# A change to a kernel

A Trainium2 kernel in Tile. Each change is traced through the code before it is run; then its result is given, and at the end why.

## The reference

~~~python
import numpy as np
import jax
import jax.numpy as jnp
def _softmax(x, axis=-1):
    return jax.nn.softmax(x, axis=axis)
def _gelu(x):
    return jax.nn.gelu(x, approximate=True)
def _silu(x):
    return jax.nn.silu(x)
def _sigmoid(x):
    return jax.nn.sigmoid(x)
def _layernorm(x, axis=-1, eps=1e-05):
    m = jnp.mean(x, axis=axis, keepdims=True)
    v = jnp.var(x, axis=axis, keepdims=True)
    return (x - m) / jnp.sqrt(v + eps)
def _scatter_add(tgt, idx, src, axis=0):
    return tgt.at[idx].add(src)
def _segment_sum(src, seg, n):
    return jax.ops.segment_sum(src, seg, n)
kernel_name = 'mk_seq_postln_d1_jaxref_r4_eff9ad'
def setup_inputs(seed: int=0):
    np.random.seed(seed)
    _w = jnp.asarray
    def _L0_attn_setup():
        import jax, jax.numpy as jnp
        import numpy as np
        import math
        def _alibi_slopes(n_heads):
            def pow2(n):
                start = 2 ** (-2 ** (-(math.log2(n) - 3)))
                return [start ** i for i in range(n)]
            if math.log2(n_heads).is_integer():
                slopes = pow2(n_heads)
            else:
                closest = 2 ** math.floor(math.log2(n_heads))
                slopes = pow2(closest) + _alibi_slopes(2 * closest).tolist()[0::2][:n_heads - closest]
            return np.asarray(slopes, dtype=np.float32)
        key = jax.random.key(seed)
        ks = jax.random.split(key, 4)
        B, L, D = (2, 512, 256)
        s = 1.0 / math.sqrt(D)
        return {'x': jax.random.normal(ks[0], (B, L, D), jnp.float32), 'Wqkv': jax.random.normal(ks[1], (D, 3 * D), jnp.float32) * s, 'bqkv': jnp.zeros((3 * D,), jnp.float32), 'Wout': jax.random.normal(ks[2], (D, D), jnp.float32) * s, 'bout': jnp.zeros((D,), jnp.float32)}
    _L0_attn_in = _L0_attn_setup()
    def _L0_ffn_setup():
        import math
        import jax, jax.numpy as jnp
        import numpy as np
        NUM_EXPERTS = 8
        TOP_K = 2
        CAPACITY_FACTOR = 1.0
        B, S, H, I = (4, 512, 256, 1024)
        key = jax.random.key(seed)
        k_x, k_rw, k_wi, k_wo = jax.random.split(key, 4)
        x = jax.random.normal(k_x, (B, S, H), dtype=jnp.float32)
        lim = math.sqrt(6.0 / (H + NUM_EXPERTS))
        router_w = jax.random.uniform(k_rw, (NUM_EXPERTS, H), minval=-lim, maxval=lim, dtype=jnp.float32)
        router_b = jnp.zeros((NUM_EXPERTS,), dtype=jnp.float32)
        experts_inter = jax.random.normal(k_wi, (NUM_EXPERTS - 1, H, I), dtype=jnp.float32) / math.sqrt(H)
        experts_out = jax.random.normal(k_wo, (NUM_EXPERTS - 1, I, H), dtype=jnp.float32) / math.sqrt(I)
        return {'x': x, 'router_w': router_w, 'router_b': router_b, 'experts_inter': experts_inter, 'experts_out': experts_out}
    _L0_ffn_in = _L0_ffn_setup()
    _d = {'L0_attn_x': _L0_attn_in['x'], 'L0_attn_Wqkv': _L0_attn_in['Wqkv'], 'L0_attn_bqkv': _L0_attn_in['bqkv'], 'L0_attn_Wout': _L0_attn_in['Wout'], 'L0_attn_bout': _L0_attn_in['bout'], 'L0_ffn_router_w': _L0_ffn_in['router_w'], 'L0_ffn_router_b': _L0_ffn_in['router_b'], 'L0_ffn_experts_inter': _L0_ffn_in['experts_inter'], 'L0_ffn_experts_out': _L0_ffn_in['experts_out']}
    _x0 = _d['L0_attn_x']
    _d['L0_attn_x'] = jax.random.normal(jax.random.fold_in(jax.random.key(seed), 1), (2, 2048, 256), dtype=_x0.dtype)
    del _x0
    return _d
def reference(L0_attn_x, L0_attn_Wqkv, L0_attn_bqkv, L0_attn_Wout, L0_attn_bout, L0_ffn_router_w, L0_ffn_router_b, L0_ffn_experts_inter, L0_ffn_experts_out):
    def _L0_attn_ref(x, Wqkv, bqkv, Wout, bout):
        import jax, jax.numpy as jnp
        import numpy as np
        import math
        def _alibi_slopes(n_heads):
            def pow2(n):
                start = 2 ** (-2 ** (-(math.log2(n) - 3)))
                return [start ** i for i in range(n)]
            if math.log2(n_heads).is_integer():
                slopes = pow2(n_heads)
            else:
                closest = 2 ** math.floor(math.log2(n_heads))
                slopes = pow2(closest) + _alibi_slopes(2 * closest).tolist()[0::2][:n_heads - closest]
            return np.asarray(slopes, dtype=np.float32)
        n_heads = 16
        B, L, D = x.shape
        head_dim = D // n_heads
        qkv = (x @ Wqkv + bqkv).reshape(B, L, 3, n_heads, head_dim)
        q, k, v = (qkv[:, :, 0], qkv[:, :, 1], qkv[:, :, 2])
        scores = jnp.einsum('bqhd,bkhd->bhqk', q, k) / math.sqrt(head_dim)
        pos = jnp.arange(L)
        bias = -jnp.abs(pos[None, :] - pos[:, None]).astype(jnp.float32)
        slopes = jnp.asarray(_alibi_slopes(n_heads))
        scores = scores + slopes[None, :, None, None] * bias[None, None]
        probs = jax.nn.softmax(scores, axis=-1)
        out = jnp.einsum('bhqk,bkhd->bqhd', probs, v).reshape(B, L, D)
        return out @ Wout + bout
    def _L0_ffn_ref(x, router_w, router_b, experts_inter, experts_out):
        import math
        import jax, jax.numpy as jnp
        import numpy as np
        NUM_EXPERTS = 8
        TOP_K = 2
        CAPACITY_FACTOR = 1.0
        B, S, H, I = (4, 512, 256, 1024)
        batch, seq, hidden = x.shape
        n_exp = router_w.shape[0]
        n_tok = batch * seq
        cap = math.ceil(n_tok / n_exp * CAPACITY_FACTOR)
        logits = jnp.einsum('bsh,eh->bse', x, router_w) + router_b
        weights_flat = jax.nn.softmax(logits, axis=-1).reshape(n_tok, n_exp)
        x_flat = x.reshape(n_tok, hidden)
        topk_vals, topk_idx = jax.lax.top_k(weights_flat, TOP_K)
        rows = jnp.arange(n_tok)[:, None]
        topk_flat = jnp.zeros_like(weights_flat).at[rows, topk_idx].set(topk_vals)
        routing_mask = (topk_flat > 0).astype(jnp.int32)
        noop_w = topk_flat[:, -1]
        noop_mask = routing_mask[:, -1].astype(x.dtype)
        expert_w = topk_flat[:, :-1]
        expert_mask = routing_mask[:, :-1]
        sorted_indices = jnp.argsort(-expert_mask, axis=0)[:cap]
        sorted_mask = jnp.take_along_axis(expert_mask, sorted_indices, axis=0)
        used_idx = (sorted_indices * sorted_mask).reshape(-1)
        inputs = x_flat[used_idx] * sorted_mask.reshape(-1).astype(x.dtype)[:, None]
        inputs = inputs.reshape(cap, n_exp - 1, hidden)
        in_w = jnp.take_along_axis(expert_w, sorted_indices, axis=0)
        h = jax.nn.relu(jnp.einsum('ceh,ehi->cei', inputs, experts_inter))
        out = jnp.einsum('cei,eih->ceh', h, experts_out) * in_w[..., None]
        combined = jnp.zeros_like(x_flat).at[used_idx].add(out.reshape(-1, hidden))
        combined = combined + x_flat * (noop_w * noop_mask)[:, None]
        return combined.reshape(batch, seq, hidden)
    x = L0_attn_x
    x = _layernorm(x + _L0_attn_ref(x, L0_attn_Wqkv, L0_attn_bqkv, L0_attn_Wout, L0_attn_bout), axis=-1)
    x = _layernorm(x + _L0_ffn_ref(x, L0_ffn_router_w, L0_ffn_router_b, L0_ffn_experts_inter, L0_ffn_experts_out), axis=-1)
    return x
_drawn_inputs = setup_inputs
def setup_inputs(seed=0):
    import zlib
    import numpy as np
    out = dict(_drawn_inputs(seed))
    spreads = {'L0_attn_bqkv': (0.0, 0.1), 'L0_attn_bout': (0.0, 0.1), 'L0_ffn_router_b': (0.0, 0.1)}
    factors = {}
    for name, (base, spread) in spreads.items():
        noise = np.random.default_rng([zlib.crc32(name.encode()), seed]).standard_normal(out[name].shape)
        drawn = base * np.exp(spread * noise) if base else spread * noise
        out[name] = jnp.asarray(drawn.astype(out[name].dtype))
    for name, factor in factors.items():
        out[name] = (out[name] * factor).astype(out[name].dtype)
    return out
~~~

## The kernel

This version passes the check below. Parts that the changes do not touch are left out, as marked.

~~~python
import math
from contextlib import ExitStack
import numpy as np
import concourse.bass as bass
import concourse.tile as tile
from concourse import mybir
from concourse._compat import with_exitstack
from concourse.bass_types import dram_disjoint_views
from concourse.bass_types import dram_disjoint_views
F32 = mybir.dt.float32
F32R = mybir.dt.float32r
I32 = mybir.dt.int32
U32 = mybir.dt.uint32
AF = mybir.ActivationFunctionType
ALU = mybir.AluOpType
AX = mybir.AxisListType
P = 128
B, L, D = 2, 2048, 256
H, HD = 16, 16
G = 4
HG = H // G
NT = B * L // P
TB = L // P
QB = 512
NQB = L // QB
NE, CAP, FF = 7, 512, 1024
NX = NE + 1
NSLOT = NE * CAP
NTOK = B * L
ROW = D + NE + 1
EPS = 1e-5
SMALL_SCORE, SMALL_V, ZERO_EXP, SHIFT = 20.0, 1e6, 104.0, 40.0
# ... lines 33 to 36 left out
def shape_constants():
# ... lines 38 to 41 left out
    for n in range(NQB):
        lo, hi = n * QB, (n + 1) * QB
        inside, before, behind = (pos >= lo) & (pos < hi), pos < lo, pos >= hi
# ... lines 45 to 52 left out
    for g in range(G):
        for j in range(HG):
            kscale[32 * j + 16, g] = 1
            kscale[32 * j + 17 : 32 * j + 32, g] = 4 * slopes[g * HG + j]
    p = np.arange(P)
    dist = -np.abs(128 * np.arange(4)[None, :, None] + p[:, None, None] - np.arange(QB)[None, None, :])
    heads = np.zeros((P, 32), np.float32)
    for j in range(HG):
        heads[32 * j : 32 * j + HD, j] = 1
    s = slopes.astype(np.float64)
    col = np.arange(NE_COLS) - E_ZERO
    c_e = np.exp(SHIFT - s[:, None, None] * np.abs(col[None, None, :] - p[None, :, None]))
    tb, ta = np.arange(12, 0, -1), np.arange(12)
    fb = np.exp(SHIFT - s * (P * tb[None, :, None] - p[:, None, None]))
    fa = np.exp(SHIFT - s * (P * ta[None, :, None] + p[:, None, None]))
    row = np.repeat(s.reshape(G, HG), 32, axis=1)[:, :, None]
    ql = np.arange(QB)[None, None, :]
    c_fq = np.stack([np.exp(-row * ql), np.exp(-row * (QB - ql))], axis=2)
    small = np.concatenate(
        [
# ... lines 73 to 77 left out
            np.tile(NX - np.arange(NX), (P, 1)),
            np.tile(CAP * np.arange(NX), (P, 1)),
            np.tile(np.arange(NX) < NE, (P, 1)),
            (NSLOT + p)[:, None],
            np.tile(P * np.arange(8), (P, 1)),
            P * np.arange(NT)[None, :] + p[:, None],
        ],
        axis=1,
    ).astype(np.float32)
    return {
        "c_q": np.tile(q1, (HG, 1)),
# ... lines 89 to 102 stand in the diff
    const = ctx.enter_context(tc.tile_pool(name="const", bufs=1))
    small = ctx.enter_context(tc.tile_pool(name="small", bufs=2))
    ps_st = ctx.enter_context(tc.tile_pool(name="ps_st", bufs=3, space=bass.MemoryType.PSUM))
    ps_acc = ctx.enter_context(tc.tile_pool(name="ps_acc", bufs=2, space=bass.MemoryType.PSUM))
    dram = ctx.enter_context(tc.tile_pool(name="dram", bufs=1, space=bass.MemoryType.DRAM))
    xbuf = dram.tile([NSLOT + 8 * P, ROW], F32, name="xbuf")
    xbuf_by = dram_disjoint_views(xbuf[:, :], 8)
    abuf = dram.tile([NTOK, D], F32, name="abuf")
    abuf_by = dram_disjoint_views(abuf[:, :], CAP // P)
    qd = [[[dram.tile([8, 2, HD, QB], F32, name=f"qd_{b}_{m}_{i}") for i in range(NQB)] for m in range(2)] for b in range(B)]
    kd = [[[dram.tile([8, 2, HD, 2, QB], F32, name=f"kd_{b}_{m}_{i}") for i in range(NQB)] for m in range(2)] for b in range(B)]
    vd = [[dram.tile([P, 4, D], F32, name=f"vd_{b}_{i}") for i in range(NQB)] for b in range(B)]
    def st_tile(name):
        return ps_st.tile([P, 2, QB], F32, tag="st", name=name)
# ... lines 117 to 123 stand in the diff
    p_xr = ctx.enter_context(tc.tile_pool(name="p_xr", bufs=1))
    pctx = ExitStack()
    p_x = pctx.enter_context(tc.tile_pool(name="p_x", bufs=2, side="right"))
    p_s = pctx.enter_context(tc.tile_pool(name="p_s", bufs=2, side="right"))
    p_s1 = pctx.enter_context(tc.tile_pool(name="p_s1", bufs=1, side="right"))
    actx = ExitStack()
    p_k = actx.enter_context(tc.tile_pool(name="p_k", bufs=3))
    p_q = actx.enter_context(tc.tile_pool(name="p_q", bufs=2))
    p_v = actx.enter_context(tc.tile_pool(name="p_v", bufs=2))
    p_e = actx.enter_context(tc.tile_pool(name="p_e", bufs=1))
    p_pr = actx.enter_context(tc.tile_pool(name="p_pr", bufs=6))
    p_t = actx.enter_context(tc.tile_pool(name="p_t", bufs=1))
    p_pair = actx.enter_context(tc.tile_pool(name="p_pair", bufs=4))
    def load_x(b, i):
# ... lines 138 to 158 stand in the diff
        nc.sync.dma_start(out=fk_sb, in_=c_fk)
        nc.sync.dma_start(out=cs, in_=c_small)
        nc.sync.dma_start(out=rb_sb, in_=rb.partition_broadcast(P))
        nc.sync.dma_start(out=rw_sb, in_=rw.rearrange("(c p) e -> p c e", p=P))
    def load_residual(i):
        xs = x_all[:, 4 * i : 4 * i + 4, 0:D]
        nc.sync.dma_start(out=xs, in_=xv[:, 4 * i : 4 * i + 4, :])
        nc.gpsimd.tensor_tensor(xs, xs, bo_sb.unsqueeze(1).to_broadcast([P, 4, D]), ALU.add)
# ... lines 167 to 179 stand in the diff
        at += n
        return cs[:, at - n : at]
    ident, ones, before = part(P), part(P), part(P)
    part(32 + G)
    rank, first_slot, computes = part(NX), part(NX), part(NX)
    spare, spare_of = part(1), part(8)
    token = part(NT)
    keep_w = const.tile([P, NT], F32, name="keep_w")
    base = const.tile([P, 5, NX], F32, name="base")
    bad = const.tile([1, 2], F32, name="bad")
    n2 = const.tile([P, B, 2, 2, NQB], F32, name="n2")
    vm = const.tile([P, B, NQB, 2], F32, name="vm")
    def rstd(var, n, name):
        nv = small.tile([P, n], F32, tag=f"nv{n}", name=f"nv_{name}")
        s0 = small.tile([P, n], F32, tag=f"s0{n}", name=f"s0_{name}")
        r0 = small.tile([P, n], F32, tag=f"r0{n}", name=f"r0_{name}")
# ... lines 196 to 200 left out
        for _ in range(3):
# ... lines 202 to 208 left out
    def project_qk(b, m, i, xb, queue=nc.sync):
        n0 = f"{b}_{m}_{i}"
        hi = p_s.tile([P, 2, QB], F32R, tag="hi", name=f"hi_{n0}")
        lo = p_s.tile([P, 2, QB], F32R, tag="lo", name=f"lo_{n0}")
        for a, dst in ((1, kd), (0, qd)):
            ps = st_tile(f"qk_{n0}_{a}")
            for c in range(2):
                nc.tensor.matmul(
# ... lines 217 to 223 stand in the diff
                    queue.dma_start(out=to, in_=half[:, a, :].bitcast(F32))
            yield 2
        sq = p_s1.tile([P, 2, QB], F32, tag="sq", name=f"sq_{n0}")
        hf = hi.bitcast(F32)
        nc.gpsimd.tensor_tensor(sq, hf, hf, ALU.mult)
        yield 6
        ps = st_tile(f"nrm_{n0}")
        for a in range(2):
            for c in range(4):
                nc.tensor.matmul(
                    ps[32 * c : 32 * c + 32, 0, a * P : (a + 1) * P],
                    blk,
                    sq[:, a, c * P : (c + 1) * P],
                    start=True,
                    stop=True,
                )
        nc.vector.tensor_reduce(
            n2[:, b, m, :, i], ps[:, 0, 0 : 2 * P].rearrange("p (a t) -> p a t", a=2), AX.X, ALU.max
        )
    def project_v(b, i, xb, keep=None, queue=nc.sync):
        vs = p_s.tile([P, 4, D], F32, tag="vs", name=f"vs_{b}_{i}")
        for h in range(2):
            ps = st_tile(f"v_{b}_{i}_{h}")
            for u in range(2):
                for c in range(2):
                    t = 2 * h + u
                    nc.tensor.matmul(
                        ps[:, 0, u * D : (u + 1) * D],
                        xb[:, c, t * P : (t + 1) * P],
                        wv_sb[:, c, :],
                        start=(c == 0),
# ... lines 255 to 269 stand in the diff
            keep(vs)
    def project_all(b):
        xb = load_x(b, 0)
        for i in range(NQB):
            xb_next = load_x(b, i + 1) if i + 1 < NQB else None
            yield 1
            for m in range(2):
                yield from project_qk(b, m, i, xb)
                yield 2
            yield from project_v(b, i, xb)
            yield 2
            xb = xb_next
    def find_flag():
        mx = small.tile([P, 2, B, 2], F32, tag="mx", name="mx")
        top = small.tile([P, 1], F32, tag="mxt", name="mxt")
        for a in range(2):
            nc.vector.tensor_reduce(mx[:, a, :, :], n2[:, :, :, a, :], AX.X, ALU.max)
        nc.vector.tensor_reduce(top, vm.rearrange("p b i h -> p (b i h)"), AX.X, ALU.max)
        yield 4
        ps = st_tile("flag_s")
        for a in range(2):
            nc.tensor.transpose(ps[0:4, a, 0:P], mx[:, a, :, :].rearrange("p b m -> p (b m)"), ident)
        nc.tensor.transpose(ps[0:1, 0, P : 2 * P], top, ident)
        by_head = small.tile([4, 2, 32], F32, tag="mxh", name="mxh")
        nc.vector.tensor_reduce(by_head, ps[0:4, :, 0:P].rearrange("p a (c h) -> p a h c", c=4), AX.X, ALU.max)
        nc.vector.tensor_tensor(by_head[:, 0, :], by_head[:, 0, :], by_head[:, 1, :], ALU.mult)
        high = small.tile([4, 1], F32, tag="mx4", name="mx4")
        nc.vector.tensor_reduce(high, by_head[:, 0, :], AX.X, ALU.max)
# ... lines 298 to 304 stand in the diff
        nc.vector.tensor_reduce(two[:, 1:2], ps[0:1, 0, 0:4], AX.X, ALU.max)
        one = small.tile([1, 1], F32, tag="one", name="one")
        nc.vector.tensor_reduce(one, two, AX.X, ALU.max)
        nc.vector.tensor_scalar(bad[:, 0:1], one, 1.0, None, ALU.is_gt)
    def reach(g, hp):
        return int((2 * SMALL_SCORE + ZERO_EXP) / slopes[4 * g + 2 * hp + 1]) + 1
    def pieces(g, hp, n):
        r = reach(g, hp)
# ... lines 313 to 315 left out
        if g == 0:
            tiles = [4 * n + 1] + [t for t in range(TB) if t != 4 * n + 1]
            for t in tiles:
# ... lines 319 to 322 left out
                if q0 < q1:
                    found.append(("E", t, q0, q1))
            return found
        for d in range(1, 4 * n + 1):
            q1 = min(QB, up(r - P * (d - 1)))
            if q1 > 0:
                found.append(("B", 4 * n - d, 0, q1))
        partial = [f for f in found if f[3] < QB]
        found = [f for f in found if f[3] == QB]
        after = []
        for d in range(TB - 4 * n - 4):
            q0 = max(0, down(QB + P * d - r))
            if q0 < QB:
                after.append(("A", 4 * n + 4 + d, q0, QB))
# ... lines 337 to 339 left out
    def bins(found):
        made, fill = [[]], 0
        for kind, t, q0, q1 in found:
            if fill and (fill == QB or q1 - q0 == QB and kind != "E"):
                made.append([])
                fill = 0
            while q0 < q1:
                if fill == QB:
                    made.append([])
                    fill = 0
                w = min(q1 - q0, QB - fill)
                made[-1].append((kind, t, q0, q0 + w, fill))
                fill += w
# ... lines 353 to 355 left out
    ready = []
    waiting = []
    def later(gen, wait=0):
        waiting.append([step + wait, gen])
    def pump():
        for w in waiting:
            if w[0] <= step:
                try:
                    wait = next(w[1])
                except StopIteration:
                    waiting.remove(w)
                    return
                if wait is not None:
                    w[0] = step + wait
                    return
    def finish(gen):
        for w in [w for w in waiting if w[1] is gen]:
            waiting.remove(w)
        for _ in gen:
            pass
    def project_out(b, m, n, at_t):
        ps = st_tile(f"o_{b}_{m}_{n}").rearrange("p a (u e) -> p (a u) e", e=D)
        for u in range(4):
            nc.tensor.matmul(ps[:, u, :], at_t[:, u * P : (u + 1) * P], wo_sb[:, m, :], start=True, stop=True)
        xs = x_all[:, b * TB + 4 * n : b * TB + 4 * n + 4, 0:D]
        nc.vector.tensor_tensor(xs, ps, xs, ALU.add)
        if m == 1:
            yield from route(b, n)
        yield 0
    def unit_tiles(b, g):
        ks = [p_k.tile([P, L], F32R, tag="k", name=f"k_{b}_{g}_{hp}") for hp in range(2)]
        return ks, p_v.tile([P, TB, HG * HD], F32, tag="vu", name=f"vu_{b}_{g}")
# ... lines 388 to 394 stand in the diff
    def load_values(b, g, i, vu):
        nc.sync.dma_start(
            out=vu[:, 4 * i : 4 * i + 4, :], in_=vd[b][i][:, :, g * HG * HD : (g + 1) * HG * HD]
        )
    def load_unit(b, g):
        ks, vu = unit_tiles(b, g)
        for i in range(NQB):
            load_keys(b, g, i, ks)
        for i in range(NQB):
            load_values(b, g, i, vu)
# ... lines 405 to 422 stand in the diff
        v4 = vu.rearrange("p t (j d) -> p t j d", j=HG)
        if g == 0:
            nc.gpsimd.tensor_copy(va[:, :, :, 0:HD], v4)
            nc.gpsimd.memset(va[:, :, :, HD:32], 1.0)
            return va
        parts = []
        if n:
            parts.append((0, 4 * n, fk_sb[:, 0, 12 - 4 * n : 12, HG * g : HG * g + HG]))
        if n < NQB - 1:
            parts.append((4 * n + 4, TB, fk_sb[:, 1, 0 : 12 - 4 * n, HG * g : HG * g + HG]))
        for t0, t1, f in parts:
            fb = f.unsqueeze(3).to_broadcast([P, t1 - t0, HG, HD])
            nc.gpsimd.tensor_tensor(va[:, t0:t1, :, 0:HD], v4[:, t0:t1], fb, ALU.mult)
            nc.gpsimd.tensor_copy(va[:, t0:t1, :, HD:32], fb)
        d = slice(4 * n, 4 * n + 4)
        nc.gpsimd.tensor_copy(va[:, d, :, 0:HD], v4[:, d])
        nc.gpsimd.memset(va[:, d, :, HD:32], 1.0)
# ... lines 440 to 442 left out
    def add_values(s):
        blk_, made = s
        n_most = max(len(b_) for _, b_, _ in made)
        for idx in range(n_most):
            for hp, bin_, pr in made:
# ... lines 448 to 450 left out
                for jj in range(2):
                    j = 2 * hp + jj
                    key = (kind, j)
                    blk_["left"][key] -= q1 - q0
                    nc.tensor.matmul(
                        blk_["acc"](kind)[32 * j : 32 * j + 32, q0:q1],
                        blk_["va"][:, t, j, :],
                        pr[:, jj, c0 : c0 + q1 - q0],
# ... lines 459 to 465 left out
    def block(b, g, n, ks, va, e_t, f_t, q_t):
# ... lines 467 to 470 left out
        for hp in range(2):
# ... lines 472 to 512 left out
        for i in range(max(len(p_) for p_ in packed)):
            made = []
            for hp in range(2):
# ... lines 516 to 530 left out
                pr = p_pr.tile([P, 2, QB], F32, tag="pr", name=f"pr_{n0}_{i}_{hp}")
# ... lines 532 to 544 left out
    def route(b, n):
        last = (b, n) == (B - 1, NQB - 1)
# ... lines 547 to 561 left out
        ps = st_tile(f"rt_{n0}")
# ... lines 563 to 567 left out
        xr = p_xr.tile([P, 4, ROW], F32, tag="xr", name=f"xr_{n0}").rearrange("p u d -> p (u d)")[:, 0 : 2 * QB].rearrange("p (c l) -> p c l", c=2)
# ... lines 569 to 593 left out
        top, tot = thin("top"), thin("tot")
# ... lines 595 to 624 left out
        kept = p_xr.tile([P, 4, ROW], F32, tag="xr", name=f"kept_{n0}")[:, :, 0:D]
# ... lines 626 to 632 left out
        ps = st_tile(f"cnt_{n0}")
# ... lines 634 to 650 left out
        slot_i = p_rt.tile([P, 2, 4], U32, tag="slot", name=f"slot_{n0}")
        for k in range(2):
            nc.vector.tensor_tensor(tmp, hot[k], pos, ALU.mult)
            nc.vector.tensor_reduce(top, tmp, AX.X, ALU.add)
            nc.vector.scalar_tensor_tensor(
                tot, top, 0.0, spare_of[:, 4 * k : 4 * k + 4], ALU.is_ge, ALU.mult
            )
            nc.vector.scalar_tensor_tensor(slot_i[:, k, :], top, spare, tot, ALU.add, ALU.add)
        for u in range(4):
            for k in range(2):
                nc.gpsimd.indirect_dma_start(
                    out=xbuf_by[4 * k + u],
                    out_offset=bass.IndirectOffsetOnAxis(ap=slot_i[:, k, u : u + 1], axis=0),
# ... lines 664 to 666 left out
        if (b, n) == (B - 1, NQB - 2):
            one = small.tile([1, 1], F32, tag="one", name="fill")
            nc.vector.tensor_reduce(one, base[0:1, 0, 0:NE], AX.X, ALU.min)
            nc.vector.tensor_scalar(bad[:, 1:2], one, float(CAP), None, ALU.is_lt)
            nc.vector.tensor_reduce(one, bad, AX.X, ALU.max)
            nc.vector.tensor_scalar(flag, one, 0.0, None, ALU.is_gt)
        routed.append((b, n))
    NC = FF // P
    def load_expert(e):
        w1_sb = p_w.tile([P, 2, FF], F32, tag="w1", name=f"w1_{e}")
        w2_sb = p_w.tile([P, NC, D], F32, tag="w2", name=f"w2_{e}")
        nc.sync.dma_start(out=w1_sb, in_=w1[e].rearrange("(c p) f -> p c f", p=P))
        nc.sync.dma_start(out=w2_sb, in_=w2[e].rearrange("(c p) d -> p c d", p=P))
        return w1_sb, w2_sb
    mctx = ExitStack()
    mctx.enter_context(tc.manual_schedule(engines={mybir.EngineType.PE, mybir.EngineType.Activation}))
    units = [(b, g, range(NQB)) for b in range(B) for g in range(G)]
    units[-3:] = [(1, g, n) for n in (range(NQB - 1), range(NQB - 1, NQB)) for g in (1, 2, 3)]
# ... lines 685 to 737 stand in the diff
        fs = None if f_t is None else (f_t[:, 0, :], f_t[:, 1, :])
# ... lines 739 to 746 stand in the diff
            if g or va is None:
                va = values(b, g, n, vu)
            if n + 1 in blocks:
                q_next = load_q(b, g, n + 1)
            elif u + 1 < len(units):
                nb, ng, nblocks = units[u + 1]
                if (nb, ng) == (0, 2):
                    finish(other_half)
                if (nb, ng) == (1, 0):
                    finish(second)
                nxt = load_unit(nb, ng)
                q_next = load_q(nb, ng, nblocks[0])
            block(b, g, n, ks, va, e_t, fs, q_t)
            q_t = q_next
        if u + 1 < len(units):
            loaded = nxt, load_tables(nb, ng), q_next
        if (b, g) == (0, 1):
            later(second)
        if (b, g) == (0, G - 1):
            later(find_flag())
        if (b, g) == (1, 0):
            pctx.close()
            p_w = ctx.enter_context(tc.tile_pool(name="p_w", bufs=2, side="right"))
            expert_w = {0: load_expert(0)}
            p_x0 = ctx.enter_context(tc.tile_pool(name="p_x0", bufs=1, side="right"))
    while pending:
        add_values(pending.pop(0))
    while len(routed) < B * NQB - 1:
        step += 1
        pump()
    while len(waiting) > 1:
        step += 1
        pump()
    actx.close()
    p_f = ctx.enter_context(tc.tile_pool(name="p_f", bufs=2))
    p_y = ctx.enter_context(tc.tile_pool(name="p_y", bufs=4))
# ... lines 783 to 786 left out
    out_by = [out_rows] + dram_disjoint_views(out_rows, CAP // P - 1)
    def expert_x(e):
        xe = (p_f if e else p_x0).tile([P, CAP // P, ROW], F32, tag="xe", name=f"xe_{e}")
        nc.sync.dma_start(out=xe, in_=xbuf[e * CAP : (e + 1) * CAP, :].rearrange("(s p) d -> p s d", p=P))
        return xe
    def transpose_xe(e, xe):
        ps = st_tile(f"xep_{e}")
        for c in range(2):
            for s in range(CAP // P):
                nc.tensor.transpose(ps[:, c, s * P : (s + 1) * P], xe[:, s, c * P : (c + 1) * P], ident)
        xet = p_f.tile([P, 2, CAP], F32, tag="xet", name=f"xet_{e}")
# ... lines 798 to 833 left out
    rows, scales = {}, {}
# ... lines 835 to 936 left out
    while waiting:
# ... lines 938 to 941 left out
def general_path(ctx, tc, x, wq, wk, wv, wo, bq, bk, bv, bout, rw, rb, w1, w2, c_q, c_k, c_dist, c_small, out):
    nc = tc.nc
    slopes = alibi_slopes()
    const = ctx.enter_context(tc.tile_pool(name="g_const", bufs=1))
    small = ctx.enter_context(tc.tile_pool(name="g_small", bufs=2))
    ps_st = ctx.enter_context(tc.tile_pool(name="g_ps_st", bufs=3, space=bass.MemoryType.PSUM))
    ps_acc = ctx.enter_context(tc.tile_pool(name="g_ps_acc", bufs=2, space=bass.MemoryType.PSUM))
    dram = ctx.enter_context(tc.tile_pool(name="g_dram", bufs=1, space=bass.MemoryType.DRAM))
    xbuf = dram.tile([NSLOT + P, D], F32, name="gp_xbuf")
    ybuf = dram.tile([NSLOT + P, D], F32, name="gp_ybuf")
    def st_tile(name):
        return ps_st.tile([P, 2, QB], F32, tag="st", name=name)
# ... lines 954 to 960 left out
    wv_sb = const.tile([P, 2, D], F32, name="gp_wv_sb")
    wo_sb = const.tile([P, G, D], F32, name="gp_wo_sb")
# ... lines 963 to 975 left out
    bv_sb = const.tile([P, D], F32, name="gp_bv_sb")
    bo_sb = const.tile([P, D], F32, name="gp_bo_sb")
# ... lines 978 to 991 left out
    ident, ones, before = part(P), part(P), part(P)
# ... lines 993 to 1016 left out
    p_rt = ctx.enter_context(tc.tile_pool(name="g_p_rt", bufs=1))
    actx = ExitStack()
    p_xt = actx.enter_context(tc.tile_pool(name="g_p_xt", bufs=1))
    p_qk = actx.enter_context(tc.tile_pool(name="g_p_qk", bufs=2))
    p_pr = actx.enter_context(tc.tile_pool(name="g_p_pr", bufs=3))
    p_one = actx.enter_context(tc.tile_pool(name="g_p_one", bufs=1))
    xts = {}
    def transpose_x(b):
        xt = p_xt.tile([P, 2, L], F32, tag="xt", name=f"gp_xt_{b}")
# ... lines 1026 to 1036 left out
    def project(b, g):
        if g == 0:
            transpose_x(b)
        xt = xts[b]
# ... lines 1041 to 1055 left out
        ps = st_tile(f"gp_v_{n0}")
# ... lines 1057 to 1076 left out
    def shift(b, g, qt, kt):
        n0 = f"{b}_{g}"
        for t in range(TB):
# ... lines 1080 to 1103 left out
            top = small.tile([P, HG], F32, tag="top", name=f"gp_top_{n0}_{t}")
# ... lines 1105 to 1112 left out
    def attend(b, g, qt, kt, va, at_t, n):
        n0 = f"{b}_{g}_{n}"
        acc = ps_acc.tile([P, QB], F32, tag="acc", name=f"gp_acc_{n0}")
        for t in range(TB):
            for hp in range(2):
# ... lines 1118 to 1137 left out
                pr = p_pr.tile([P, 2, QB], F32, tag="pr", name=f"gp_pr_{n0}_{t}_{hp}")
# ... lines 1139 to 1156 left out
    def route(b):
# ... lines 1158 to 1165 left out
        for i in range(TB // 4):
# ... lines 1167 to 1173 left out
            xr = p_rt.tile([P, 2, QB], F32, tag="xr", name=f"gp_xr_{b}_{i}")
# ... lines 1175 to 1200 left out
        top, tot = thin("top"), thin("tot")
# ... lines 1202 to 1224 left out
        ps = st_tile(f"gp_cnt_{b}")
# ... lines 1226 to 1286 left out
    for e in range(NE):
        w1_sb = p_w.tile([P, 2, FF], F32, tag="w1", name=f"gp_w1_{e}")
        w2_sb = p_w.tile([P, NC, D], F32, tag="w2", name=f"gp_w2_{e}")
# ... lines 1290 to 1293 left out
        ps = st_tile(f"gp_xep_{e}")
# ... lines 1295 to 1315 left out
        ps = st_tile(f"gp_y_{e}").rearrange("p a (u d) -> p (a u) d", d=D)
# ... lines 1317 to 1321 left out
        ye = p_f.tile([P, CAP // P, D], F32, tag="ye", name=f"gp_ye_{e}")
        nc.scalar.copy(ye, ps)
        nc.sync.dma_start(out=ybuf[e * CAP : (e + 1) * CAP, :].rearrange("(s p) d -> p s d", p=P), in_=ye)
    of = out.rearrange("b (t p) d -> p (b t) d", p=P)
    p_y = ctx.enter_context(tc.tile_pool(name="g_p_y", bufs=8))
    for i in range(NT // 4):
        mv = small.tile([P, 4, 2], F32, tag="mv2", name=f"gp_mv2_{i}")
        for u in range(4):
# ... lines 1330 to 1332 left out
            for k in range(2):
                y = p_y.tile([P, D], F32, tag="y", name=f"gp_y_{t}_{k}")
                nc.gpsimd.indirect_dma_start(
# ... lines 1336 to 1338 left out
                    in_offset=bass.IndirectOffsetOnAxis(ap=slot_i[:, t, k : k + 1], axis=0),
                )
                ys.append(y)
# ... lines 1342 to 1344 left out
            st6 = small.tile([P, 6], F32, tag="st6", name=f"gp_st6o_{t}")
            nc.vector.bn_stats(st6, xs)
            nc.vector.bn_aggr(mv[:, u, :], st6)
        rs = rstd(mv[:, :, 1], 4, f"ln2_{i}")
        for u in range(4):
            xs = x_all[:, 4 * i + u, :]
            nc.vector.tensor_scalar(xs, xs, mv[:, u, 0:1], rs[:, u : u + 1], ALU.subtract, ALU.mult)
        nc.sync.dma_start(out=of[:, 4 * i : 4 * i + 4, :], in_=x_all[:, 4 * i : 4 * i + 4, :])
# ... lines 1353 to 1358 stand in the diff
    a = {k: np.asarray(v) for k, v in inputs.items()}
    wqkv, bqkv = a["L0_attn_Wqkv"], a["L0_attn_bqkv"]
    wo = np.ascontiguousarray(heads_apart(a["L0_attn_Wout"].T).T)
    arrays = {
        "x": a["L0_attn_x"],
# ... lines 1364 to 1371 stand in the diff
        "wo": wo.reshape(G, P, D).transpose(1, 0, 2).reshape(P, G * D),
        "wod": a["L0_attn_Wout"].reshape(2, 2, HG, HD, D).transpose(2, 1, 3, 0, 4).reshape(P, 2 * D),
        "bq": heads_apart(bqkv[:D]).reshape(G, P).T,
        "bk": heads_apart(bqkv[D : 2 * D]).reshape(G, P).T,
        "bv": bqkv[2 * D :],
        "bout": a["L0_attn_bout"],
        "rw": a["L0_ffn_router_w"].T,
        "rb": a["L0_ffn_router_b"],
        "w1": a["L0_ffn_experts_inter"],
        "w2": a["L0_ffn_experts_out"],
        **shape_constants(),
    }
    arrays = {k: np.ascontiguousarray(v) for k, v in arrays.items()}
# ... lines 1385 to 1394 stand in the diff
        tc.strict_bb_all_engine_barrier()
        need = nc.values_load(flag[0:1, 0:1], min_val=0, max_val=1)
        with tc.If(need > 0):
            general_path(tc, **general, out=out)
    r = run_bass_kernel_spmd(nc, [{f"in_{k}": v for k, v in arrays.items()}], core_ids=[0])
    return r.results[0]["out_0"]
~~~

## The check

Each version is built for the chip and then run in the instruction-level simulator with its race detector on. The run must end, and the outputs must be finite and agree with the reference within bounds. A version can fail by a data race, a semaphore race, a deadlock, NaN or inf, wrong values, a read of memory that it has not written, or a refusal by the build. The simulator fills memory that was never written with NaN and refuses most reads of bytes that still belong to an earlier tile. Tile gives a tile its slot at its first write; tiles of one tag take their slots in the order in which the code first writes them, while other ready work may be reordered; a deadlock over slots is found when the kernel is built.

## Change 1, to the kernel above

~~~diff
--- before.py
+++ after.py
@@ -89,14 +89,13 @@
         "c_k": np.tile(k1, (HG, 1)),
         "c_dist": dist.astype(np.float32).reshape(P, 4 * QB),
         "c_small": small,
-        "c_blk": (p[:, None] // HD == np.arange(32)[None, :]).astype(np.float32),
         "c_e": c_e.astype(np.float32),
         "c_fk": np.stack([fb, fa], axis=1).astype(np.float32),
         "c_fq": c_fq.astype(np.float32),
     }
 @with_exitstack
 def fast_path(
-    ctx, tc, x, xt, wq, wk, wv, wo, bq, bk, bv, bout, rw, rb, w1, w2, c_small, c_blk, c_e, c_fk, c_fq, flag, out
+    ctx, tc, x, xt, w0, first, wq, wk, wv, wo, bout, rw, rb, w1, w2, c_small, c_e, c_fk, c_fq, flag, out
 ):
     nc = tc.nc
     slopes = alibi_slopes()
@@ -117,7 +116,7 @@
     wqk_sb = const.tile([P, 2, 2, D], F32, name="wqk_sb")
     wv_sb = const.tile([P, 2, D], F32, name="wv_sb")
     wo_sb = const.tile([P, 2, D], F32, name="wo_sb")
-    bqk_sb = const.tile([P, 2, 2], F32, name="bqk_sb")
+    first_sb = const.tile([P, first.shape[1]], F32, name="first_sb")
     cs = const.tile([P, c_small.shape[1]], F32, name="cs")
     x_all = const.tile([P, NT, ROW], F32, name="x_all")
     p_rt = ctx.enter_context(tc.tile_pool(name="p_rt", bufs=2))
@@ -138,21 +137,26 @@
         xb = p_x.tile([P, 2, QB], F32, tag="xb", name=f"xb_{b}_{i}")
         nc.sync.dma_start(out=xb, in_=xt[b].rearrange("(c p) l -> p c l", p=P)[:, :, i * QB : (i + 1) * QB])
         return xb
-    xbs = [load_x(0, 0), load_x(0, 1)]
-    for a, w, bias in ((1, wk, bk), (0, wq, bq)):
-        nc.scalar.dma_start(out=wqk_sb[:, a, :, :], in_=w.rearrange("(c p) m -> p c m", p=P))
-        nc.scalar.dma_start(out=bqk_sb[:, a, :], in_=bias)
-    nc.scalar.dma_start(out=wv_sb, in_=wv.rearrange("(c p) m -> p c m", p=P))
-    bv_sb = const.tile([P, D], F32, name="bv_sb")
-    nc.scalar.dma_start(out=bv_sb, in_=bv.partition_broadcast(P))
-    blk = const.tile([P, 32], F32, name="blk")
-    nc.scalar.dma_start(out=blk, in_=c_blk)
+    w0_sb = p_xr.tile([P, 4 * ROW], F32, tag="xr", name="w0_sb")[:, 0 : 8 * P].rearrange(
+        "p (c h a m) -> p c h a m", c=2, h=2, a=2
+    )
+    nc.scalar.dma_start(out=first_sb, in_=first)
+    nc.scalar.dma_start(out=w0_sb, in_=w0.rearrange("(c p) (h a m) -> p c h a m", p=P, h=2, a=2))
+    xbs = [load_x(0, 0)]
+    nc.sync.dma_start(out=wqk_sb[:, 1, :, :], in_=wk.rearrange("(c p) m -> p c m", p=P))
+    xbs.append(load_x(0, 1))
+    nc.sync.dma_start(out=wqk_sb[:, 0, :, :], in_=wq.rearrange("(c p) m -> p c m", p=P))
+    nc.sync.dma_start(out=wv_sb, in_=wv.rearrange("(c p) m -> p c m", p=P))
+    bqk_sb = first_sb[:, 6:10].rearrange("p (a m) -> p a m", a=2)
+    bv_sb = first_sb[:, 10:12]
+    blk = first_sb[:, 12:44]
     fk_sb = const.tile([P, 2, 12, H], F32, name="fk_sb")
     bo_sb = const.tile([P, D], F32, name="bo_sb")
     rb_sb = const.tile([P, NX], F32, name="rb_sb")
     rw_sb = const.tile([P, 2, NX], F32, name="rw_sb")
-    fill = p_xr.tile([P, 4, ROW], F32, tag="xr", name="fill")
+    fill = []
     xv = x.rearrange("b (t p) d -> p (b t) d", p=P)
+    last = {}
     def load_rest():
         nc.sync.dma_start(out=bo_sb, in_=bout.partition_broadcast(P))
         nc.sync.dma_start(out=wo_sb, in_=wo.rearrange("p (m e) -> p m e", m=2))
@@ -167,13 +171,22 @@
         nc.gpsimd.tensor_copy(x_all[:, 4 * i : 4 * i + 4, D + NE].bitcast(U32), token[:, 4 * i : 4 * i + 4])
     def clear_slots():
         for e in range(NE):
-            nc.sync.dma_start(out=xbuf[e * CAP : (e + 1) * CAP, :].rearrange("(s p) d -> p s d", p=P), in_=fill)
+            nc.sync.dma_start(out=xbuf[e * CAP : (e + 1) * CAP, :].rearrange("(s p) d -> p s d", p=P), in_=fill[0])
         nc.sync.dma_start(
-            out=abuf[NTOK - QB : NTOK, :].rearrange("(s p) d -> p s d", p=P), in_=fill[:, :, 0:D]
+            out=abuf[NTOK - QB : NTOK, :].rearrange("(s p) d -> p s d", p=P), in_=fill[0][:, :, 0:D]
         )
+    def whole_bias():
+        yield 0
+        rows = p_pr.tile([P, 2, QB], F32, tag="pr", name="bv_rows")[:, :, 0:P]
+        nc.vector.tensor_copy(rows, bv_sb.unsqueeze(2).to_broadcast([P, 2, P]))
+        ps = st_tile("bo")
+        for m in range(2):
+            nc.tensor.matmul(ps[:, 0, 0:D], rows[:, m, :], wo_sb[:, m, :], start=(m == 0), stop=(m == 1))
+        nc.vector.tensor_tensor(bo_sb, ps[:, 0, 0:D], bo_sb, ALU.add)
     def make_fill():
-        nc.gpsimd.memset(fill, 0.0)
-        nc.gpsimd.tensor_copy(fill[:, :, D + NE].bitcast(U32), token[:, NT - 4 : NT])
+        fill.append(p_xr.tile([P, 4, ROW], F32, tag="xr", name="fill"))
+        nc.gpsimd.memset(fill[0], 0.0)
+        nc.gpsimd.tensor_copy(fill[0][:, :, D + NE].bitcast(U32), token[:, NT - 4 : NT])
     at = 0
     def part(n):
         nonlocal at
@@ -217,7 +230,10 @@
                     ps[:, 0, :], wqk_sb[:, a, c, m * P : (m + 1) * P], xb[:, c, :], start=(c == 0), stop=(c == 1)
                 )
             bias = bqk_sb[:, a, m : m + 1]
-            nc.vector.tensor_scalar(hi[:, a, :], ps[:, 0, :], bias, None, ALU.add)
+            if (b, m) == (0, 0):
+                nc.scalar.activation(hi[:, a, :], ps[:, 0, :], AF.Identity, bias=bias)
+            else:
+                nc.vector.tensor_scalar(hi[:, a, :], ps[:, 0, :], bias, None, ALU.add)
             nc.vector.scalar_tensor_tensor(lo[:, a, :], ps[:, 0, :], bias, hi[:, a, :].bitcast(F32), ALU.add, ALU.subtract)
             for r, half in enumerate((hi, lo)):
                 for to in (dst[b][m][i][:, c, :, r, :] for c in range(2)) if a else (dst[b][m][i][:, r, :, :],):
@@ -255,15 +271,14 @@
                         stop=(c == 1),
                     )
             vh = vs[:, 2 * h : 2 * h + 2, :]
-            nc.vector.tensor_tensor(
-                vh,
-                ps[:, 0, :].rearrange("p (u d) -> p u d", d=D),
-                bv_sb.unsqueeze(1).to_broadcast([P, 2, D]),
-                ALU.add,
-            )
-            nc.vector.tensor_reduce(
-                vm[:, b, i, h : h + 1], vh.rearrange("p u d -> p (u d)"), AX.X, ALU.max, apply_absolute_value=True
-            )
+            vf, top = vh.rearrange("p u d -> p (u d)"), vm[:, b, i, h : h + 1]
+            if b == 0:
+                nc.scalar.copy(vf, ps[:, 0, :])
+                nc.scalar.activation(ps[:, 0, :], ps[:, 0, :], AF.Square, accum_out=top)
+            else:
+                nc.vector.tensor_copy(vf, ps[:, 0, :])
+                nc.vector.tensor_reduce(top, vf, AX.X, ALU.max, apply_absolute_value=True)
+                nc.gpsimd.tensor_tensor(top, top, top, ALU.mult)
             yield 2
         queue.dma_start(out=vd[b][i], in_=vs)
         if keep is not None:
@@ -298,7 +313,7 @@
         nc.vector.tensor_scalar(high, high, 0.99 / (4 * SMALL_SCORE) ** 2 / 0.98, None, ALU.mult)
         two = small.tile([1, 2], F32, tag="two", name="two")
         nc.vector.tensor_reduce(two[:, 0:1], ps[0:1, 0, P : 2 * P], AX.X, ALU.max)
-        nc.vector.tensor_scalar(two[:, 0:1], two[:, 0:1], 1.0 / SMALL_V, None, ALU.mult)
+        nc.vector.tensor_scalar(two[:, 0:1], two[:, 0:1], 1.0 / SMALL_V**2, None, ALU.mult)
         yield 4
         ps = st_tile("flag_t")
         nc.tensor.transpose(ps[0:1, 0, 0:4], high, ident[0:4, 0:4])
@@ -388,7 +403,7 @@
     def load_keys(b, g, i, ks, queue=nc.sync):
         for hp in range(2):
             h0 = 4 * (g % 2) + 2 * hp
-            queue.dma_start(
+            last["k"] = queue.dma_start(
                 out=ks[hp][:, i * QB : (i + 1) * QB].bitcast(F32),
                 in_=kd[b][g // 2][i][h0 : h0 + 2].rearrange("h i d r c -> (h i d r) c"),
             )
@@ -405,18 +420,23 @@
         return ks, vu
     def load_tables(b, g, queue=nc.sync):
         e = p_e.tile([P, HG, NE_COLS], F32, tag="e", name=f"e_{b}_{g}")
-        queue.dma_start(out=e, in_=c_e[HG * g : HG * g + HG].rearrange("h p x -> p h x"))
+        for j in range(0, HG, 2 if queue is nc.scalar else HG):
+            hs = slice(j, j + (2 if queue is nc.scalar else HG))
+            queue.dma_start(out=e[:, hs, :], in_=c_e[HG * g : HG * g + HG][hs].rearrange("h p x -> p h x"))
         f = None
         if g:
             f = p_e.tile([P, 2, QB], F32, tag="f", name=f"f_{b}_{g}")
-            nc.sync.dma_start(out=f, in_=c_fq[g])
+            with tc.issue_after(last["q"].ins):
+                nc.sync.dma_start(out=f, in_=c_fq[g])
         return e, f
     def load_q(b, g, n, queue=nc.sync):
         q = p_q.tile([P, 2, QB], F32R, tag="q", name=f"q_{b}_{g}_{n}")
         for hp in range(2):
             h0 = 4 * (g % 2) + 2 * hp
             rows = qd[b][g // 2][n][h0 : h0 + 2].rearrange("h r d c -> (h r d) c")
-            queue.dma_start(out=q[:, hp, :].bitcast(F32), in_=rows.unsqueeze(1).to_broadcast([64, 2, QB]))
+            last["q"] = queue.dma_start(
+                out=q[:, hp, :].bitcast(F32), in_=rows.unsqueeze(1).to_broadcast([64, 2, QB])
+            )
         return q
     def values(b, g, n, vu):
         va = p_v.tile([P, TB, HG, 32], F32, tag="va", name=f"va_{b}_{g}_{n}")
@@ -685,53 +705,98 @@
     ks, vu = unit_tiles(0, 0)
     va_first = p_v.tile([P, TB, HG, 32], F32, tag="va", name="va_0_0_0")
     nc.gpsimd.memset(va_first[:, :, :, HD:32], 1.0)
-    def first_block(i):
-        queue = nc.sync if i else nc.scalar
-        gen = project_qk(0, 0, i, xbs[i], queue)
-        next(gen)
-        if i == 0:
-            first_tables.append(load_tables(0, 0, queue))
-        next(gen)
-        load_keys(0, 0, i, ks, queue)
-        if i == 0:
-            q_first.append(load_q(0, 0, 0, queue))
+    def early(hp):
+        ps = st_tile(f"qk0_{hp}")
+        for a in range(2):
+            for c in range(2):
+                nc.tensor.matmul(ps[:, a, :], w0_sb[:, c, hp, a, :], xbs[0][:, c, :], start=(c == 0), stop=(c == 1))
+        for a in range(2):
+            both = p_pr.tile([P, 2, QB], F32, tag="pr", name=f"both_{hp}_{a}")
+            nc.scalar.activation(
+                both[:, 0, :], ps[:, a, :], AF.Identity, bias=first_sb[:, 2 * hp + a : 2 * hp + a + 1]
+            )
+            nc.vector.tensor_copy(both[:, 1, :].bitcast(F32R), both[:, 0, :])
+            nc.vector.scalar_tensor_tensor(
+                q_first[:, hp, :] if a else ks[hp][:, 0:QB],
+                both[:, 1, :],
+                first_sb[:, 4 + a : 5 + a],
+                both[:, 0, :],
+                ALU.mult,
+                ALU.add,
+            )
+    def first_values(i):
         def keep(vs):
             nc.gpsimd.tensor_copy(
                 va_first[:, 4 * i : 4 * i + 4, :, 0:HD],
                 vs[:, :, 0 : HG * HD].rearrange("p t (j d) -> p t j d", j=HG),
             )
-        for _ in project_v(0, i, xbs[i], keep, queue):
+        for _ in project_v(0, i, xbs[i], keep):
             pass
-        xbs.append(load_x(0, (i + 2) % NQB))
-        ready.append(i)
-        return gen
-    def other_blocks(gen):
-        for i in range(2, NQB):
+    def next_x():
+        if len(xbs) < 2 * NQB:
+            xbs.append(load_x(0, len(xbs) % NQB))
+    def first_blocks():
+        one = project_qk(0, 0, 1, xbs[1])
+        next(one)
+        load_keys(0, 0, 1, ks)
+        yield 0
+        first_values(0)
+        yield 0
+        next(one)
+        yield 0
+        first_values(1)
+        ready.append(1)
+        yield 0
+        nought = project_qk(0, 0, 0, xbs[0])
+        for _ in range(2):
+            next(nought)
             yield 0
-            nxt_gen = first_block(i)
-            yield 0
+        next_x()
+        next_x()
+        for gen in (one, nought):
             for _ in gen:
                 yield 0
-            gen = nxt_gen
+        gen = iter(())
+        for i in range(2, NQB):
+            two = project_qk(0, 0, i, xbs[i])
+            next(two)
+            yield 0
+            next(two)
+            load_keys(0, 0, i, ks)
+            yield 0
+            first_values(i)
+            next_x()
+            ready.append(i)
+            for _ in gen:
+                yield 0
+            gen = two
         for _ in gen:
             yield 0
+        yield from whole_bias()
         for i in range(NQB):
             yield 1
             yield from project_qk(0, 1, i, xbs[NQB + i])
-            if i + 2 < NQB:
-                xbs.append(load_x(0, i + 2))
+            next_x()
             yield 3
-    q_first, first_tables = [], []
-    gen0 = first_block(0)
-    gen1 = first_block(1)
-    for _ in gen0:
-        pass
-    load_rest()
+    still = p_pr.tile([P, 2, QB], F32, tag="pr", name="still")
+    nc.vector.memset(still, 0.0)
+    for i in range(3):
+        nc.tensor.matmul(st_tile(f"still_{i}")[:, 0, :], still[:, 1, 0:P], still[:, 0, :], start=True, stop=True)
+    tiny = small.tile([1, 1], F32, tag="one", name="tiny")
+    nc.scalar.activation(tiny, still[0:1, 0, 0:1], AF.Exp)
+    q_first = p_q.tile([P, 2, QB], F32R, tag="q", name="q_0_0_0")
+    first_tables = load_tables(0, 0, nc.scalar)
+    for hp in range(2):
+        early(hp)
+    ready.append(0)
     nc.vector.memset(base, 0.0)
+    other_half = first_blocks()
+    next(other_half)
+    later(other_half)
+    with tc.issue_after(last["k"].ins):
+        load_rest()
     make_fill()
-    loaded = (ks, vu), first_tables[0], q_first[0]
-    other_half = other_blocks(gen1)
-    later(other_half)
+    loaded = (ks, vu), first_tables, q_first
     second = project_all(1)
     for u, (b, g, blocks) in enumerate(units):
         (ks, vu), (e_t, f_t), q_t = loaded
@@ -739,8 +804,9 @@
         va = va_first if u == 0 else None
         for n in blocks:
             if u in (1, 2):
-                load_residual(NQB * (u - 1) + n)
-            while u == 0 and len(ready) < min(n + 2, NQB):
+                with tc.issue_after(last["q"].ins):
+                    load_residual(NQB * (u - 1) + n)
+            while u == 0 and n and len(ready) < min(n + 2, NQB):
                 pump()
             if u == 1 and n == 2:
                 clear_slots()
@@ -1353,6 +1419,24 @@
 def heads_apart(a):
     a = a.reshape(*a.shape[:-1], H, HD)
     return np.concatenate([a, np.zeros_like(a)], axis=-1).reshape(*a.shape[:-2], H * 32)
+def first_operands(wqkv, bqkv):
+    p = np.arange(P)
+    cols = [2 * HD * hp + HD * (p // 64) + p % 32 // 2 + D * a for hp in range(2) for a in (1, 0)]
+    bv = bqkv[2 * D :].reshape(2, 2, HG, HD).transpose(2, 1, 3, 0).reshape(P, 2)
+    return {
+        "w0": np.concatenate([wqkv[:, c] for c in cols], axis=1),
+        "first": np.concatenate(
+            [
+                np.stack([bqkv[c] for c in cols], axis=1),
+                np.stack([-(p % 2), -(p // 32 % 2)], axis=1),
+                bqkv[:D].reshape(2, P).T,
+                bqkv[D : 2 * D].reshape(2, P).T,
+                bv,
+                p[:, None] // HD == np.arange(32)[None, :],
+            ],
+            axis=1,
+        ).astype(np.float32),
+    }
 def kernel(**inputs):
     import concourse.bacc as bacc
     from concourse.bass_utils import run_bass_kernel_spmd
@@ -1364,8 +1448,7 @@
         "xt": a["L0_attn_x"].transpose(0, 2, 1),
         "wqd": wqkv[:, :D],
         "wkd": wqkv[:, D : 2 * D],
-        "bqd": bqkv[:D].reshape(2, P).T,
-        "bkd": bqkv[D : 2 * D].reshape(2, P).T,
+        **first_operands(wqkv, bqkv),
         "wq": heads_apart(wqkv[:, :D]),
         "wk": heads_apart(wqkv[:, D : 2 * D]),
         "wv": wqkv[:, 2 * D :],
@@ -1385,10 +1468,10 @@
     nc = bacc.Bacc("TRN2", target_bir_lowering=False, num_devices=1)
     args = {k: nc.dram_tensor(f"in_{k}", v.shape, F32, kind="ExternalInput").ap() for k, v in arrays.items()}
     out = nc.dram_tensor("out_0", (B, L, D), F32, kind="ExternalOutput").ap()
-    fast = {k: v for k, v in args.items() if k not in ("wq", "wk", "wo", "bq", "bk", "c_q", "c_k", "c_dist")}
-    for k in ("wq", "wk", "wo", "bq", "bk"):
+    fast = {k: v for k, v in args.items() if k not in ("wq", "wk", "wo", "bq", "bk", "bv", "c_q", "c_k", "c_dist")}
+    for k in ("wq", "wk", "wo"):
         fast[k] = fast.pop(k + "d")
-    general = {k: v for k, v in args.items() if k not in ("xt", "wqd", "wkd", "wod", "bqd", "bkd", "c_blk", "c_e", "c_fk", "c_fq")}
+    general = {k: v for k, v in args.items() if k not in ("xt", "wqd", "wkd", "wod", "w0", "first", "c_e", "c_fk", "c_fq")}
     with tile.TileContext(nc) as tc, tc.tile_pool(name="flags", bufs=1) as flags:
         flag = flags.tile([1, 1], I32, name="flag")
         fast_path(tc, **fast, flag=flag, out=out)
~~~

### Trace

1. Hunks in the order of the diff.
 - Constants and signature: `c_blk`, `bq`, `bk`, `bv` go; `w0` and `first` arrive.
 - `first_sb` [P, 44] replaces `bqk_sb`; `w0_sb` takes the one "xr" slot of `p_xr`; `bqk_sb`, `bv_sb`, `blk` become slices of `first_sb`.
 - `fill` becomes a list filled in `make_fill`; `whole_bias` adds a term to `bo_sb` through a "pr" tile and an "st" tile.
 - `project_qk`: ScalarE writes `hi` for (b, m) = (0, 0). `project_v`: no bias; squares go to `vm`; the flag divides by `SMALL_V**2`.
 - `last["k"]` and `last["q"]` record DMAs for `issue_after`; the `e` table is loaded in halves on the scalar queue.
 - `early` computes key block 0 and q block 0 on chip; `first_blocks` replaces `first_block` and `other_blocks`.
 - Unit loop: the first `while` gains `and n`.
 - Host: `first_operands` and the argument lists.

2. Are the columns of `first` where the slices look? Four biases take 0..3, two sign columns 4..5, q bias 6..7, k bias 8..9, bv 10..11, blk 12..43. `first_sb[:, 6:10]` as (a m) gives a=0 q and a=1 k, the order that `bqk_sb[:, a, m : m + 1]` expects.

3. Does `w0` give the row layout of `load_keys`? `"h i d r c -> (h i d r) c"` makes partition p hold h = p//64, d = p%32//2, r = p%2. The columns `2 * HD * hp + HD * (p // 64) + p % 32 // 2 + D * a` match. For q, "(h r d)" with each row doubled gives h = p//64, r = p//32%2 and d = p%32//2, which is the same formula. In `early`, `both[:, 1]` is the rounded value; sign 0 leaves the full value, rounded on the write into F32R, and sign -1 leaves full minus rounded. These are the hi and lo rows, with signs `-(p % 2)` for keys and `-(p // 32 % 2)` for q. Values agree.

4. Space and life of `w0_sb`: 4*264 = 1056 floats, of which 1024 are used. The matmuls of `early` are its last readers, and `make_fill` writes the next "xr" tile afterwards. `fill[0]` exists before `clear_slots` in u=1.

5. Are the new operands legal? The Square ACTIVATE reads and writes fp32 PSUM, which the Trainium skill's PSUM page permits to ScalarE at 4-byte width. GpSimd's `top * top` stays in SBUF. `early` uses two PSUM banks per tile, one accumulation group per bank, each with its own `start`. The three `still` tiles take one matmul each and have no reader.

6. The value bound: b=0 stores a sum of 512 squares, b=1 a squared maximum, both divided by SMALL_V squared. The sum is at least the squared maximum, so the flag is only more cautious; at 1e12 it stays down.

7. The bias moved out of v: softmax weights sum to one, so bv @ Wout added to `bo_sb` is equivalent. `bv` and "wod" use the same transpose (2, 1, 3, 0), so the rows agree. `load_residual(0)` must be traced after `whole_bias`; the pumps inside `block` decide this, and those lines are left out.

8. Now the generator order. `project_qk` loops `for a, dst in ((1, kd), (0, qd))`, with `yield 2` at the end of each trip. The first `next` therefore traces only a=1, the stores into `kd`. The second `next` traces a=0, the stores into `qd`.

9. `first_blocks` by hand:
 - first call: `next(one)` (kd_0_0_1), `load_keys(0, 0, 1, ks)`, yield;
 - second: `first_values(0)`, yield;
 - third: `next(one)`, which writes qd_0_0_1, yield;
 - fourth: `first_values(1)`, `ready.append(1)`, yield;
 - fifth and sixth: the two halves of `nought`.
 Before the unit loop only one call is made, `next(other_half)`. What follows is `later`, `load_rest`, `make_fill` and the creation of `project_all(1)`. None of them pumps.

10. Who writes qd_0_0_1 before its first read? At u=0, n=0 the loop is `while u == 0 and n and len(ready) < min(n + 2, NQB)`. With n = 0 the condition is false, so no pump runs. `clear_slots` is not due. `va` is `va_first` and g = 0, so `values` is skipped. Then `if n + 1 in blocks:` holds, since 1 is in range(4), and `q_next = load_q(b, g, n + 1)` is traced before `block(b, g, 0, ...)`.

11. `load_q(0, 0, 1)` reads `qd[b][g // 2][n]`, that is qd[0][0][1], heads 0..1 and 2..3. The only writer is the a=0 trip of `project_qk(0, 0, 1, ...)`, two pumps away and at the earliest inside `block`. Could another path write it? `early` writes its q rows only to `q_first`, in SBUF. `project_qk(0, 1, ...)` writes qd_0_1_i. Nothing else names this tile.

12. Could the scheduler repair this? Dependencies follow the traced order: the load has no earlier write to wait for, and the later store is a write after a read, so it is held behind the load. The load thus takes DRAM bytes never written. Before the change the same loop forced `len(ready)` to 2 at n=0, and `first_block(1)` ran both `next(gen)` before appending, so the q rows existed. The added `and n` removed that cover.

13. Other trips of `load_q`: at n=1 the loop pumps until `ready` holds 0, 1, 2, and block 2's q is traced before that append. At n=2 the same holds for block 3. Only the first trip fails.

14. A second place: block 0 reaches key tile 8 for hp=1 (reach 577, 1024 - 577 = 447 < 512). Its `load_keys(0, 0, 2)` comes nine pumps into `first_blocks`. The number of pumps inside `block` stands in left-out lines, so this stays open. The slot for `rows` among the "pr" tiles likewise depends on unseen lines.

15. `issue_after` edges: `load_rest` is queued behind the key load of block 1, which needs xb1, `wqk_sb` and `first_sb`, none of them loaded by `load_rest`. `last["q"]` is set before every use, since g = 0 skips `f` and residuals start in u=1. No cycle shows.

16. Weighing: the read of qd_0_0_1 before its only write is fixed by the traced order and occurs on every schedule, at the first block's prefetch. NaN in the scores would be the consequence if the read itself were let through. The forecast is a read of never-written memory.

Verdict before the run: it reads memory that it has not written, or goes out of bounds (chance of passing: 4 in 100).

### Result

The version produced NaN or inf.

~~~text
NonfiniteError: qd_0_0_1_76 has 65536 nan elements, 100%
~~~

## Trying a fix

Steps 10 to 12 found it: qd_0_0_1 is the q tile behind the message, and its 65536 elements are 8*2*16*512, the whole tile. Dropping `and n` restores the write before `load_q`; bound n + 3 also settles step 14's key block 2.

~~~diff
--- before.py
+++ after.py
@@ -807,5 +807,5 @@
                 with tc.issue_after(last["q"].ins):
                     load_residual(NQB * (u - 1) + n)
-            while u == 0 and n and len(ready) < min(n + 2, NQB):
+            while u == 0 and len(ready) < min(n + 3, NQB):
                 pump()
             if u == 1 and n == 2:
~~~

At n=0 ten more pumps trace both halves of blocks 1 and 0, the keys of block 2 and `first_values(0)` to `first_values(2)` before `load_q(0, 0, 1)` and the first block. Every yield on that way is 0, so the loop ends. The new risk is a shifted place for `whole_bias`, whose "pr" tile shares six slots with blocks in left-out lines, or another fault behind the NaN. Both look less likely than a pass. Chance of passing: 77 in 100.

The patched version passed the check.

The run confirms that `load_q(0, 0, 1)` now follows its writer; it was not run on a chip. The fault is cured with more order than needed: ten pumps are traced ahead of block 0, where the store into qd_0_0_1 comes in the second. Bound n + 2 would cover the load with three (untested). The k half of block 1 is not among the ten: `next(other_half)` had traced it already.

"8\*2\*16\*512, the whole tile" is false: that product is 131072, and 65536 is half. It is the count of one `load_q` DMA, 64 rows read twice, 64 times 2 times 512. Bound n + 3 does trace key block 2 ahead of block 0, but that block 0 needs it rested on left-out lines and on a wrong reach: by the reference's slopes it is 408, not 577.

## Why change 1 failed

A load traced before its only writer has no dependency on it and takes unwritten bytes. The rule comes from the code and the stated check, in which the simulator fills such bytes with NaN.

Before the change `gen1 = first_block(1)`, with both `next(gen)`, ran ahead of the unit loop. A chip would be harmed too: block 1 of unit 0 would use whatever HBM held (not run).

The trace in hindsight. Steps 8 to 11 decided it, and the cause is the real one; the message reports it as NaN.

Step 12 is false in "the same loop forced `len(ready)` to 2 at n=0": `first_block(0)` and `first_block(1)` had already appended 0 and 1, so that loop pumped nothing. "The added `and n` removed that cover" is false too: `and n` only kept the new loop from replacing the cover that the direct call gave.

Step 14 is false in "reach 577": with the reference's `start ** i`, slopes[3] = 2^-1.5, and 144/0.35355 + 1 gives 408. Then 1024 - 408 = 616, beyond 512, so tile 8 is not reached. The kernel's slopes and the E bounds are left out.

Steps 7 and 14 left doubts on unseen lines. The run of the patched version closes them for its own order: it traces key block 2 ahead of block 0, so it does not show what the failing order would have done there.

To carry over. When start-up work moves into a generator that is pumped later, count which `yield` each buffer's store stands before and check that every prefetch, here `load_q` for block n + 1, is traced after that store. A guard moved to a later trip, like `and n`, needs the same count for the first trip.
